# A change to a kernel

A Trainium2 kernel in Tile for eight cores. Each change is traced through the code before it is run; then its result is given, and at the end why.

## The reference

~~~python
import numpy as np
import jax
import jax.numpy as jnp
def _softmax(x, axis=-1):
    return jax.nn.softmax(x, axis=axis)
def _gelu(x):
    return jax.nn.gelu(x, approximate=True)
def _silu(x):
    return jax.nn.silu(x)
def _sigmoid(x):
    return jax.nn.sigmoid(x)
def _layernorm(x, axis=-1, eps=1e-05):
    m = jnp.mean(x, axis=axis, keepdims=True)
    v = jnp.var(x, axis=axis, keepdims=True)
    return (x - m) / jnp.sqrt(v + eps)
def _scatter_add(tgt, idx, src, axis=0):
    return tgt.at[idx].add(src)
def _segment_sum(src, seg, n):
    return jax.ops.segment_sum(src, seg, n)
kernel_name = 'mk_metaformer_d1_conv_nhwc256_r4_10b186'
def setup_float32(seed: int=0):
    np.random.seed(seed)
    _w = jnp.asarray
    def _rec_inputs():
        import jax
        import jax.numpy as jnp
        _gk = jax.random.key(0)
        x = -0.000125 + 0.9999 * jax.random.normal(jax.random.fold_in(_gk, 1), (32, 16, 16, 64), jnp.float32)
        return x
    x = _rec_inputs()
    def _L0_conv_setup():
        import jax, jax.numpy as jnp
        import numpy as np
        from jax import lax
        HEADS, DK, DV, WSZ = (8, 32, 32, 8)
        SCALE = DK ** (-0.5)
        def _conv(t, w):
            return lax.conv_general_dilated(t, w, (1, 1), 'SAME', dimension_numbers=('NHWC', 'HWIO', 'NHWC'))
        key = jax.random.key(0)
        ks = jax.random.split(key, 8)
        B, H, W, C = (32, 16, 16, 64)
        s1 = 1.0 / np.sqrt(C)
        s3 = 1.0 / np.sqrt(9 * C)
        return {'x': jax.random.normal(ks[0], (B, H, W, C), jnp.float32), 'w_q': jax.random.normal(ks[1], (1, 1, C, DK * HEADS), jnp.float32) * s1, 'w_k': jax.random.normal(ks[2], (1, 1, C, DK * HEADS), jnp.float32) * s1, 'w_v': jax.random.normal(ks[3], (1, 1, C, DV * HEADS), jnp.float32) * s1, 'w_local': jax.random.normal(ks[4], (3, 3, DV * HEADS, DV * HEADS), jnp.float32) * s3, 'b_local': jnp.zeros((DV * HEADS,), jnp.float32), 'w_out': jax.random.normal(ks[5], (1, 1, DV * HEADS, C), jnp.float32) * s1, 'b_out': jnp.zeros((C,), jnp.float32)}
    _L0_conv_all = _L0_conv_setup()
    _L0_conv_in = {k: v for k, v in _L0_conv_all.items() if k in ('w_q', 'w_k', 'w_v', 'w_local', 'b_local', 'w_out', 'b_out')}
    del _L0_conv_all
    def _L0_ffn_setup():
        import jax, jax.numpy as jnp
        import numpy as np
        TOP_K = 2
        key = jax.random.key(0)
        ks = jax.random.split(key, 4)
        B, L, D, H, E = (8, 1024, 64, 256, 8)
        s = 0.02
        return {'x': jax.random.normal(ks[0], (B, L, D), jnp.float32), 'Wg': jax.random.normal(ks[1], (D, E), jnp.float32) * s, 'bg': jnp.zeros((E,), jnp.float32), 'W1': jax.random.normal(ks[2], (E, D, H), jnp.float32) * s, 'b1': jnp.zeros((E, H), jnp.float32), 'W2': jax.random.normal(ks[3], (E, H, D), jnp.float32) * s, 'b2': jnp.zeros((E, D), jnp.float32)}
    _L0_ffn_all = _L0_ffn_setup()
    _L0_ffn_in = {k: v for k, v in _L0_ffn_all.items() if k in ('Wg', 'bg', 'W1', 'b1', 'W2', 'b2')}
    del _L0_ffn_all
    return {'x': x, 'L0_conv_w_q': _L0_conv_in['w_q'], 'L0_conv_w_k': _L0_conv_in['w_k'], 'L0_conv_w_v': _L0_conv_in['w_v'], 'L0_conv_w_local': _L0_conv_in['w_local'], 'L0_conv_b_local': _L0_conv_in['b_local'], 'L0_conv_w_out': _L0_conv_in['w_out'], 'L0_conv_b_out': _L0_conv_in['b_out'], 'L0_ffn_Wg': _L0_ffn_in['Wg'], 'L0_ffn_bg': _L0_ffn_in['bg'], 'L0_ffn_W1': _L0_ffn_in['W1'], 'L0_ffn_b1': _L0_ffn_in['b1'], 'L0_ffn_W2': _L0_ffn_in['W2'], 'L0_ffn_b2': _L0_ffn_in['b2']}
def reference_float32(x, L0_conv_w_q, L0_conv_w_k, L0_conv_w_v, L0_conv_w_local, L0_conv_b_local, L0_conv_w_out, L0_conv_b_out, L0_ffn_Wg, L0_ffn_bg, L0_ffn_W1, L0_ffn_b1, L0_ffn_W2, L0_ffn_b2):
    import jax
    import jax.numpy as jnp
    def _L0_conv_ref(x, w_q, w_k, w_v, w_local, b_local, w_out, b_out):
        import jax, jax.numpy as jnp
        import numpy as np
        from jax import lax
        HEADS, DK, DV, WSZ = (8, 32, 32, 8)
        SCALE = DK ** (-0.5)
        def _conv(t, w):
            return lax.conv_general_dilated(t, w, (1, 1), 'SAME', dimension_numbers=('NHWC', 'HWIO', 'NHWC'))
        B, H, W, C = x.shape
        nx, ny = (H // WSZ, W // WSZ)
        q = _conv(x, w_q)
        k = _conv(x, w_k)
        v = _conv(x, w_v)
        local_out = _conv(v, w_local) + b_local
        def to_windows(t, d):
            t = t.reshape(B, nx, WSZ, ny, WSZ, HEADS, d)
            return t.transpose(0, 1, 3, 5, 2, 4, 6).reshape(B * nx * ny, HEADS, WSZ * WSZ, d)
        qw, kw, vw = (to_windows(q, DK), to_windows(k, DK), to_windows(v, DV))
        dots = jnp.einsum('bhid,bhjd->bhij', qw, kw) * SCALE
        attn = jax.nn.softmax(dots, axis=-1)
        out = jnp.einsum('bhij,bhjd->bhid', attn, vw)
        out = out.reshape(B, nx, ny, HEADS, WSZ, WSZ, DV)
        out = out.transpose(0, 1, 4, 2, 5, 3, 6).reshape(B, H, W, HEADS * DV)
        out = out + local_out
        out = _conv(out, w_out) + b_out
        return out
    def _L0_ffn_ref(x, Wg, bg, W1, b1, W2, b2):
        import jax, jax.numpy as jnp
        import numpy as np
        TOP_K = 2
        B, L, D = x.shape
        E = W1.shape[0]
        xf = x.reshape(-1, D)
        gate_logits = xf @ Wg + bg
        top_w, top_i = jax.lax.top_k(gate_logits, TOP_K)
        top_w = jax.nn.softmax(top_w, axis=-1)
        w_dense = jnp.sum(jax.nn.one_hot(top_i, E, dtype=xf.dtype) * top_w[..., None], axis=1)
        out = jnp.zeros_like(xf)
        for e in range(E):
            h = jax.nn.gelu(xf @ W1[e] + b1[e], approximate=False)
            out = out + w_dense[:, e:e + 1] * (h @ W2[e] + b2[e])
        return out.reshape(B, L, D)
    def _gn(v, G=32, eps=1e-05):
        B_, H_, W_, C_ = v.shape
        g = v.reshape(B_, H_, W_, G, C_ // G)
        m = jnp.mean(g, axis=(1, 2, 4), keepdims=True)
        s = jnp.var(g, axis=(1, 2, 4), keepdims=True)
        return ((g - m) / jnp.sqrt(s + eps)).reshape(v.shape)
    def _ln_c(v, eps=1e-06):
        m = jnp.mean(v, axis=-1, keepdims=True)
        s = jnp.var(v, axis=-1, keepdims=True)
        return (v - m) / jnp.sqrt(s + eps)
    def _ln_t(v, eps=1e-05):
        m = jnp.mean(v, axis=-1, keepdims=True)
        s = jnp.var(v, axis=-1, keepdims=True)
        return (v - m) / jnp.sqrt(s + eps)
    def _to_tokens(v):
        B_, H_, W_, C_ = v.shape
        return v.reshape(B_, H_ * W_, C_)
    def _from_tokens(t, like):
        return t.reshape(like.shape)
    x = x + _L0_conv_ref(_ln_c(x), L0_conv_w_q, L0_conv_w_k, L0_conv_w_v, L0_conv_w_local, L0_conv_b_local, L0_conv_w_out, L0_conv_b_out)
    t = _to_tokens(x)
    t = t + _L0_ffn_ref(_ln_t(t), L0_ffn_Wg, L0_ffn_bg, L0_ffn_W1, L0_ffn_b1, L0_ffn_W2, L0_ffn_b2)
    x = _from_tokens(t, x)
    return x
_drawn_inputs = setup_float32
def setup_float32(seed=0):
    import zlib
    import numpy as np
    out = dict(_drawn_inputs(seed))
    spreads = {'L0_conv_b_local': (0.0, 0.1),
     'L0_conv_b_out': (0.0, 0.34),
     'L0_ffn_bg': (0.0, 0.654),
     'L0_ffn_b1': (0.0, 0.8),
     'L0_ffn_b2': (0.0, 0.492)}
    factors = {'L0_ffn_Wg': 3.725, 'L0_ffn_W1': 8.0, 'L0_ffn_W2': 8.0}
    for name, (base, spread) in spreads.items():
        noise = np.random.default_rng([zlib.crc32(name.encode()), seed]).standard_normal(out[name].shape)
        drawn = base * np.exp(spread * noise) if base else spread * noise
        out[name] = jnp.asarray(drawn.astype(out[name].dtype))
    for name, factor in factors.items():
        out[name] = (out[name] * factor).astype(out[name].dtype)
    return out
def setup_inputs():
    return {k: jnp.asarray(v).astype(jnp.bfloat16) for k, v in setup_float32(0).items()}
def reference(**inputs):
    out = reference_float32(**{k: v.astype(jnp.float32) for k, v in inputs.items()})
    return jax.tree.map(lambda v: v.astype(jnp.bfloat16), out)
~~~

## The kernel

This version passes the check below.

~~~python
from concourse import mybir
from concourse.libnrt import (
    PhysicalAddress,
    get_dma_mask_from_physical,
    logical_to_physical_core_id,
)
F32, BF, FH = mybir.dt.float32, mybir.dt.bfloat16, mybir.dt.float16
AF, ALU, AX = mybir.ActivationFunctionType, mybir.AluOpType, mybir.AxisListType
PHYS = lambda k, node=0: logical_to_physical_core_id(k, node, trn_type="TRN2")
def input_shard_spec():
    return {"x": (("core_a", "core_b", "hbm"), None, None, None)}
def send_to_root(tc, cc, sem, recv, slot_of, src, first):
    total = sum(
        bin(get_dma_mask_from_physical(PHYS(r), PHYS(0))).count("1") for r in range(1, 8)
    )
    for arm in tc.SwitchCoreId([mybir.EngineType.Pool], n=512):
        r = arm.logical % 8
        if r == 0:
            if first:
                cc.wait_entry_barrier(synchronizes=[recv])
            cc.wait_inc(sem, total, acquire=[recv])
            continue
        root = PHYS(arm.logical - r, arm.node_id_4)
        pa = PhysicalAddress.from_phys(root, node_id=arm.node_id_4)
        cc.remote_dma(
            slot_of(r), src, remote_sem=sem, pid=pa.pnc, routing_id=pa.rid,
            dma_engine_mask=get_dma_mask_from_physical(arm.pa.phys, root),
        )
def kernel(tc, ins, outs):
    from contextlib import ExitStack
    with ExitStack() as es:
        es.enter_context(tc.manual_schedule())
        build(tc, ins, outs, es)
def build(tc, ins, outs, es):
    nc = tc.nc
    V, S, G, T = nc.vector, nc.scalar, nc.gpsimd, nc.tensor
    flat = lambda a: a.rearrange("b h w c -> (b h w) c")
    xv = flat(ins["x"][:, :, :, :]).rearrange("(h p t) c -> h p t c", h=2, t=4)
    ov = flat(outs[0][:, :, :, :]).rearrange("(r h p t) c -> h p r (t c)", r=8, h=2, t=4)
    cp = es.enter_context(tc.tile_pool(name="const", bufs=1))
    wk = es.enter_context(tc.tile_pool(name="work", bufs=2))
    sm = es.enter_context(tc.tile_pool(name="small", bufs=4))
    pb = es.enter_context(tc.psum_pool(name="pbig", bufs=1))
    med = lambda i, shape, dt=F32: pb.tile(shape, dt, name=f"med{i}", tag=f"med{i}")
    big = lambda i: pb.tile([128, 2, 512], F32, name=f"big{i}", tag=f"big{i}")
    x = [cp.tile([128, 4, 64], BF, name=f"x{h}") for h in range(2)]
    nc.sync.dma_start(out=x[0][:], in_=xv[0])
    nc.scalar.dma_start(out=x[1][:], in_=xv[1])
    wq = cp.tile([64, 256], BF, name="wq")
    wk_ = cp.tile([128, 256], BF, name="wk_")
    wv = cp.tile([64, 256], BF, name="wv")
    sq = lambda k: ins[k][:, :, :, :].rearrange("a b i o -> (a b i) o")
    nc.sync.dma_start(out=wq[:], in_=sq("L0_conv_w_q"))
    nc.scalar.dma_start(out=wk_[64:128, :], in_=sq("L0_conv_w_k"))
    nc.sync.dma_start(out=wv[:], in_=sq("L0_conv_w_v"))
    wl = cp.tile([128, 2, 9, 256], BF, name="wl")
    wlv = ins["L0_conv_w_local"][:, :, :, :].rearrange("a b (k i) o -> k i (a b) o", k=2)
    for k in range(2):
        nc.sync.dma_start(out=wl[:, k], in_=wlv[k])
    wo = cp.tile([128, 2, 64], BF, name="wo")
    nc.sync.dma_start(out=wo[:], in_=sq("L0_conv_w_out").rearrange("(g p) o -> p g o", p=128))
    wop = cp.tile([128, 2, 64], BF, name="wop")
    wopv = sq("L0_conv_w_out").rearrange("(g s q) o -> g q s o", g=2, s=2)
    for g in range(2):
        nc.sync.dma_start(out=wop[64 * g:64 * g + 64], in_=wopv[g])
    w1 = cp.tile([128, 8, 256], BF, name="w1")
    nc.sync.dma_start(out=w1[0:64], in_=ins["L0_ffn_W1"][:, :, :].rearrange("e d h -> d e h"))
    wg = cp.tile([65, 8], BF, name="wg")
    nc.sync.dma_start(out=wg[0:64], in_=ins["L0_ffn_Wg"][:, :])
    w2 = cp.tile([128, 8, 2, 64], BF, name="w2")
    nc.sync.dma_start(out=w2[:], in_=ins["L0_ffn_W2"][:, :, :].rearrange("e (k p) d -> p (e k) d", p=128))
    bl = cp.tile([128, 2], BF, name="bl")
    bo = cp.tile([1, 64], BF, name="bo")
    b2r = cp.tile([32, 64], BF, name="b2r")
    idb = cp.tile([128, 128], BF, name="idb")
    G.memset(idb[:], 1.0)
    G.affine_select(out=idb[:], in_=idb[:], pattern=[[-1, 128]], compare_op=ALU.is_equal,
                    fill=0.0, base=0, channel_multiplier=1)
    mhalf = cp.tile([128, 4], F32, name="mhalf")
    G.memset(mhalf[:], -0.5)
    xpad = cp.tile([128, 4, 18, 18], FH, name="xpad")
    G.memset(xpad[:], 0.0)
    wrm = cp.tile([128, 512], BF, name="wrm")
    V.memset(wrm[:], 0.0)
    ones = cp.tile([128, 128], FH, name="ones")
    V.memset(ones[:], 1.0)
    vs = [cp.tile([128, 4, 8, 33], FH, name=f"vs{h}") for h in range(2)]
    for h in range(2):
        V.memset(vs[h][:, :, :, 32:33], 1.0)
    recv = [cp.tile([128, 7, 256], BF, name=f"recv{h}") for h in range(2)]
    V.memset(recv[0][:], 0.0)
    idh = cp.tile([128, 128], FH, name="idh")
    V.tensor_copy(idh[:], idb[:])
    S.copy(recv[1][:], wrm[:, 0:256].unsqueeze(1).broadcast_to([128, 7, 256]))
    selc = cp.tile([128, 2, 8], F32, name="selc")
    selk = cp.tile([128, 8, 64], BF, name="selk")
    wc = cp.tile([128, 2, 3, 64], FH, name="wc")
    xa = [cp.tile([128, 512], FH, name=f"xa{h}") for h in range(2)]
    def spin(ps, n, cols=512):
        for _ in range(n):
            T.matmul(out=ps, lhsT=wrm[:, 0:128], rhs=wrm[:, 0:cols], start=True, stop=True, skip_group_check=True)
    xc, xn = {}, {}
    def norm_stats(key, src, eps):
        st = sm.tile([128, 4, 6], F32, name="st")
        mv = sm.tile([128, 4, 2], F32, name="mv")
        rstd = sm.tile([128, 4], F32, name="rstd")
        for t in range(4):
            V.bn_stats(out=st[:, t], in_=src[:, t])
        for t in range(4):
            V.bn_aggr(out=mv[:, t], in_=st[:, t])
        V.tensor_scalar(out=rstd[:], in0=mv[:, :, 1], scalar1=eps, scalar2=None, op0=ALU.add)
        G.tensor_tensor(out=rstd[:], in0=rstd[:], in1=mhalf[:], op=ALU.pow)
        c = wk.tile([128, 4, 64], F32, name="xc")
        V.tensor_tensor(out=c[:], in0=src[:], in1=mv[:, :, 0:1].broadcast_to([128, 4, 64]), op=ALU.subtract)
        xc[key] = c, rstd
    def norm_apply(key):
        c, rstd = xc[key]
        n = wk.tile([128, 4, 64], FH, name="xn")
        V.tensor_tensor(out=n[:], in0=c[:], in1=rstd[:].unsqueeze(2).broadcast_to([128, 4, 64]), op=ALU.mult)
        xn[key] = n
    wvT = cp.tile([128, 2, 64], BF, name="wvT")
    aT = cp.tile([128, 2, 9, 64], FH, name="aT")
    def fold_wv(slot):
        pv = med(slot, [128, 2, 64], BF)
        for k in range(2):
            T.transpose(out=pv[:, k], in_=wv[:, 128 * k:128 * k + 128], identity=idb[0:64, 0:64])
        S.copy(wvT[:], pv[:])
    pas = {}
    def fold_a(slot, part, warm=0):
        pa = pas[part] = med(slot, [128, 8, 64])
        spin(pa[:].rearrange("p u c -> p (u c)"), warm)
        for u in range(8 * part, min(18, 8 * part + 8)):
            oh, tap = divmod(u, 9)
            for k in range(2):
                T.matmul(out=pa[:, u % 8], lhsT=wl[:, k, tap, 128 * oh:128 * oh + 128],
                         rhs=wvT[:, k], start=k == 0, stop=k == 1, skip_group_check=True)
    def fold_ae(part, copy):
        lo, hi = 8 * part, min(18, 8 * part + 8)
        copy(aT[:].rearrange("p o k c -> p (o k) c")[:, lo:hi], pas[part][:, 0:hi - lo])
    def fold_b(slot):
        pw = pas["b"] = med(slot, [128, 2, 3, 64])
        for tap in range(9):
            dr, dc = divmod(tap, 3)
            dst = pw[0:64, 0, dc] if dr == 0 else pw[64:128, dr - 1, dc]
            for oh in range(2):
                T.matmul(out=dst, lhsT=aT[:, oh, tap], rhs=wo[:, oh], start=oh == 0, stop=oh == 1)
    def fold_be(copy):
        copy(wc[64:128], pas["b"][64:128])
        copy(wc[0:64, 0], pas["b"][0:64, 0])
    blb = cp.tile([128, 2, 128], BF, name="blb")
    qs = [cp.tile([128, 2, 512], FH, name=f"qs{h}") for h in range(2)]
    ks = [cp.tile([128, 2, 512], FH, name=f"ks{h}") for h in range(2)]
    xw = [cp.tile([128, 512], FH, name=f"xw{h}") for h in range(2)]
    def transposes(slot, h, copy):
        px = med(slot, [128, 4, 128], FH)
        for t in range(4):
            T.transpose(out=px[0:64, t], in_=xn[h][:, t], identity=idh[:])
            T.transpose(out=px[64:128, t], in_=xn[h][:, t], identity=idh[:])
        copy(xw[h][:].rearrange("c (w n r g t) -> c w r n g t", w=4, n=2, r=8, g=2),
             px[:].rearrange("c t (w r n g) -> c w r n g t", w=4, r=8, n=2))
    def pad(h):
        for b in range(2):
            for lo, r in ((0, 1), (64, 0)):
                for n in range(2):
                    G.tensor_copy(
                        xpad[lo:lo + 64, 2 * h + b, r:r + 16, 1 + 8 * n:9 + 8 * n].rearrange("c (m r) w -> c m r w", m=2),
                        xw[h][lo:lo + 64].rearrange("c (b m n r w) -> c b n m r w", b=2, m=2, n=2, r=8)[:, b, n])
    pqk = {}
    def q_mm(h, banks):
        for g in range(2):
            T.matmul(out=banks[g], lhsT=wq[:, 128 * g:128 * g + 128], rhs=xw[h][0:64, :], start=True, stop=True)
        pqk[h, 0] = banks
    def k_mm(slot, h):
        pqk[h, 1] = pk = big(slot)
        for g in range(2):
            T.matmul(out=pk[:, g], lhsT=wk_[64:128, 128 * g:128 * g + 128], rhs=xw[h][64:128, :], start=True, stop=True)
    def q_out(h, g):
        S.mul(qs[h][:, g], pqk[h, 0][g], 32.0 ** -0.5)
    def k_out(h, copy, lo=0, hi=2):
        copy(ks[h][:, lo:hi], pqk[h, 1][:, lo:hi])
    pvs = {}
    def v_mm(slot, h):
        pvv = pvs[h] = big(slot)
        for wp in range(4):
            for ny in range(2):
                T.matmul(out=pvv[64 * ny:64 * ny + 64, wp // 2, 256 * (wp % 2):256 * (wp % 2) + 256],
                         lhsT=xw[h][0:64, 128 * wp + 64 * ny:128 * wp + 64 * ny + 64],
                         rhs=wv[:], start=True, stop=True)
    def v_out(h, copy, lo=0, hi=2):
        copy(vs[h][:, 2 * lo:2 * hi, :, 0:32], pvs[h][:, lo:hi].rearrange("p a (w h d) -> p (a w) h d", w=2, d=32))
    def win(a, r, g, wp, ny):
        return a[32 * r:32 * r + 32, g, 128 * wp + 64 * ny:128 * wp + 64 * ny + 64]
    def scores(ps, rr, lhs, rhs, mT=None):
        for g in range(2):
            for wp in range(4):
                c, k = 256 * g + 64 * wp, 4 * g + wp
                if mT is not None:
                    for r in (2 * rr, 2 * rr + 1):
                        for ny in range(2):
                            T.matmul(out=ps[64 * ny:64 * ny + 64, r % 2, c:c + 64],
                                     lhsT=selk[32 * r:32 * r + 32, k], rhs=mT[32 * r:32 * r + 32, 64 * ny:64 * ny + 64],
                                     start=True, stop=False, tile_position=(32 * r, 64 * ny), skip_group_check=True)
                for r in (2 * rr, 2 * rr + 1):
                    for ny in range(2):
                        T.matmul(out=ps[64 * ny:64 * ny + 64, r % 2, c:c + 64],
                                 lhsT=win(lhs, r, g, wp, ny), rhs=win(rhs, r, g, wp, ny),
                                 start=mT is None, stop=True, skip_group_check=mT is not None)
    sc, mxs, m4s, mTs, pr, ots = {}, {}, {}, {}, {}, {}
    def s_mm(slot, h, rr):
        sc[h, rr] = big(slot)
        scores(sc[h, rr], rr, qs[h], ks[h])
    def row_max(h, rr):
        mx = sm.tile([128, 2, 8], F32, name="mx")
        V.tensor_reduce(out=mx[:], in_=sc[h, rr][:].rearrange("p r (k j) -> p r k j", j=64), axis=AX.X, op=ALU.max)
        m4 = sm.tile([128, 4, 16], BF, name="m4")
        V.tensor_scalar(out=m4[:], in0=mx[:].rearrange("p r k -> p (r k)").unsqueeze(1).broadcast_to([128, 4, 16]),
                        scalar1=-1.0, scalar2=None, op0=ALU.mult)
        m4s[h, rr] = m4
    pmts = {}
    def max_T(slot, h, rr):
        if rr == 0:
            pmts[h] = med(slot, [128, 128], BF)
            mTs[h] = wk.tile([128, 128], BF, name="mT")
        lo = 64 * rr
        T.transpose(out=pmts[h][lo:lo + 64], in_=m4s[h, rr][:].rearrange("p c k -> p (c k)"), identity=idb[:])
    def max_out(h, rr, copy):
        lo = 64 * rr
        copy(mTs[h][lo:lo + 64], pmts[h][lo:lo + 64])
    def expo(h, rr):
        p = wk.tile([128, 2, 2, 4, 64], FH, name=f"p{rr}")
        S.activation(out=p[:].rearrange("p r g w i -> p r (g w i)"), in_=sc[h, rr][:], func=AF.Exp)
        pr[h, rr] = p
    def probs(slot, h, rr, warm=0):
        ps = big(slot)
        spin(ps[:, 0], warm)
        scores(ps, rr, ks[h], qs[h], mTs[h])
        sc[h, rr] = ps
    pos = {}
    def av_mm(slot, h, rr):
        po = big(slot)
        for off in range(2):
            for wl_ in range(2):
                for g in range(2):
                    for r in range(2):
                        for ny in range(2):
                            wh = ny ^ off
                            lo, c = 64 * ny, 33 * (4 * wl_ + 2 * g + r)
                            T.matmul(out=po[lo:lo + 64, wh, c:c + 33],
                                     lhsT=pr[h, rr][lo:lo + 64, r, g, 2 * wh + wl_],
                                     rhs=vs[h][lo:lo + 64, 2 * wh + wl_, 4 * g + 2 * rr + r], start=True, stop=True,
                                     tile_position=(lo, lo))
        pos[h, rr] = po
    def av_out(h, rr):
        pv = pos[h, rr][:, :, 0:264].rearrange("p w (k d) -> p w k d", d=33)
        rc = sm.tile([128, 2, 8], F32, name="rc")
        V.reciprocal(rc[:], pv[:, :, :, 32])
        ot = wk.tile([128, 4, 128], FH, name=f"ot{rr}")
        V.tensor_tensor(out=ot[:].rearrange("p (a b) (k d) -> p a (b k) d", a=2, d=32), in0=pv[:, :, :, 0:32],
                        in1=rc[:].unsqueeze(3).broadcast_to([128, 2, 8, 32]), op=ALU.mult)
        ots[h, rr] = ot
    pts, os_ = {}, {}
    def untoken(slot, h, rr):
        if rr == 0:
            os_[h] = wk.tile([128, 2, 512], FH, name="o")
        if slot == 2:
            if rr == 0:
                pts[h] = pb.tile([128, 2, 8, 128], FH, name="big2", tag="big2")
            pt = pts[h, rr] = pts[h][:, rr, 0:4]
        else:
            pt = pts[h, rr] = med(slot, [128, 4, 128], FH)[:]
        for wp in range(4):
            T.transpose(out=pt[:, wp].rearrange("p (r n c) -> p n r c", r=8, n=2),
                        in_=ots[h, rr][:, wp], identity=idh[:])
    def untoken_out(h, rr, copy):
        copy(os_[h][:, rr], pts[h, rr].rearrange("p w i -> p (w i)"))
    cT = [cp.tile([128, 256], FH, name=f"cT{h}") for h in range(2)]
    pcs = {}
    def conv(slot, h, warm=0):
        pc = pcs[h] = med(slot, [128, 256])
        spin(pc[:], warm, 256)
        for grp in range(2):
            for dc in range(3):
                for b in range(2):
                    T.matmul(out=pc[64 * b:64 * b + 64].rearrange("c (r w) -> c r w", r=16), lhsT=wc[:, grp, dc],
                             rhs=xpad[:, 2 * h + b, grp:grp + 16, dc:dc + 16],
                             start=grp == 0 and dc == 0, stop=grp == 1 and dc == 2, skip_group_check=True)
    def conv_out(h, copy):
        copy(cT[h][:], pcs[h][:])
    x2s, accp = {}, {}
    def project_a(slot, h):
        acc = accp[h] = med(slot, [128, 4, 64])
        for g in range(2):
            T.matmul(out=acc[:], lhsT=blb[:, g], rhs=wo[:, g].unsqueeze(1).broadcast_to([128, 4, 64]),
                     start=g == 0, stop=False, skip_group_check=True)
        T.matmul(out=acc[:], lhsT=ones[0:1, :], rhs=bo[:].unsqueeze(1).broadcast_to([1, 4, 64]),
                 start=False, stop=False, skip_group_check=True)
        for t in range(4):
            for b in range(2):
                lo = 64 * b
                T.matmul(out=acc[lo:lo + 64, t], lhsT=cT[h][lo:lo + 64, t::4], rhs=idh[lo:lo + 64, lo:lo + 64],
                         start=False, stop=False, skip_group_check=True)
    def project_b(h):
        acc = accp[h]
        for rr in range(2):
            for t in range(4):
                T.matmul(out=acc[:, t], lhsT=os_[h][:, rr, t::4], rhs=wop[:, rr], start=False, stop=rr == 1, skip_group_check=True)
        x2 = x2s[h] = cp.tile([128, 4, 64], F32, name=f"x2{h}")
        V.tensor_tensor(out=x2[:], in0=acc[:], in1=x[h][:], op=ALU.add)
    b2b = cp.tile([32, 4, 64], FH, name="b2b")
    def build_b2():
        G.tensor_copy(b2b[:], b2r[:].unsqueeze(1).broadcast_to([32, 4, 64]))
        G.affine_select(out=b2b[:], in_=b2b[:], pattern=[[-8, 4], [0, 64]], compare_op=ALU.is_ge,
                        fill=0.0, base=0, channel_multiplier=1)
        G.affine_select(out=b2b[:], in_=b2b[:], pattern=[[8, 4], [0, 64]], compare_op=ALU.is_ge,
                        fill=0.0, base=7, channel_multiplier=-1)
    def ffn_in(slot, h):
        px = med(slot, [64, 4, 128], FH)
        for t in range(4):
            T.transpose(out=px[:, t], in_=xn[2 + h][:, t], identity=idh[:])
        V.tensor_copy(xa[h][0:64, :], px[:].rearrange("c t p -> c (t p)"))
    gt = {}
    bc8 = lambda a: a.unsqueeze(2).broadcast_to([128, 4, 8])
    def gates_a(slot, h):
        pg = med(slot, [128, 4, 8])
        for t in range(4):
            T.matmul(out=pg[:, t], lhsT=xa[h][0:65, 128 * t:128 * t + 128], rhs=wg[:], start=True, stop=True)
        lg = sm.tile([128, 4, 8], F32, name="lg")
        V.tensor_copy(lg[:], pg[:])
        top = sm.tile([128, 4, 8], F32, name="top")
        for t in range(4):
            V.max(out=top[:, t], in_=lg[:, t])
        d = sm.tile([128, 4], F32, name="d")
        V.tensor_tensor(out=d[:], in0=top[:, :, 0], in1=top[:, :, 1], op=ALU.subtract)
        m1 = sm.tile([128, 4, 8], F32, name="m1")
        m2 = sm.tile([128, 4, 8], F32, name="m2")
        V.tensor_tensor(out=m1[:], in0=lg[:], in1=bc8(top[:, :, 0]), op=ALU.is_ge)
        V.tensor_tensor(out=m2[:], in0=lg[:], in1=bc8(top[:, :, 1]), op=ALU.is_ge)
        gt[h] = d, m1, m2
    def gates_b(h):
        d, m1, m2 = gt[h]
        th = sm.tile([128, 4], F32, name="th")
        S.activation(out=th[:], in_=d[:], func=AF.Tanh, scale=0.5)
        w2nd = sm.tile([128, 4], F32, name="w2nd")
        V.tensor_scalar(out=w2nd[:], in0=th[:], scalar1=-0.5, scalar2=0.5, op0=ALU.mult, op1=ALU.add)
        V.tensor_tensor(out=m1[:], in0=m1[:], in1=bc8(th[:]), op=ALU.mult)
        V.tensor_tensor(out=m2[:], in0=m2[:], in1=bc8(w2nd[:]), op=ALU.mult)
        w = sm.tile([128, 4, 8], F32, name="w")
        V.tensor_tensor(out=w[:], in0=m1[:], in1=m2[:], op=ALU.add)
        wh = sm.tile([128, 4, 8], FH, name="wh")
        V.tensor_copy(wh[:], w[:])
        gt[h] = w, wh
    acc = {}
    def gates_c(slot, h):
        pt = med(slot, [32, 128], FH)
        T.transpose(out=pt[:], in_=gt[h][1][:].rearrange("p t e -> p (t e)"), identity=idh[:])
        wT = sm.tile([32, 128], FH, name="wT")
        V.tensor_copy(wT[:], pt[:])
        gt[h] = gt[h][0], wT
    def gates_d(slot, h):
        pb2 = med(slot, [128, 4, 64])
        T.matmul(out=pb2[:].rearrange("p t c -> p (t c)"), lhsT=gt[h][1][:], rhs=b2b[:].rearrange("p t c -> p (t c)"),
                 start=True, stop=True)
        acc[h] = cp.tile([128, 4, 64], F32, name=f"acc{h}")
        V.tensor_tensor(out=acc[h][:], in0=pb2[:], in1=x2s[h][:], op=ALU.add)
    Sc, Vc = S.copy, V.tensor_copy
    pq0 = big(0)
    spin(pq0[:, 0], 9)
    G.memset(w1[64:128].rearrange("p e h -> p (e h)").bitcast(mybir.dt.uint32), 0)
    norm_stats(0, x[0], 1e-6)
    norm_stats(1, x[1], 1e-6)
    norm_apply(0)
    fold_wv(0)
    transposes(1, 0, Sc)
    norm_apply(1)
    for b in range(2):
        V.tensor_tensor(out=selc[:, b], in0=idb[:, 40 * b:40 * b + 8], in1=idb[:, 64 + 40 * b:72 + 40 * b], op=ALU.add)
    V.tensor_tensor(out=selc[:, 0], in0=selc[:, 0], in1=selc[:, 1], op=ALU.add)
    V.tensor_copy(selk[:], selc[:, 0].unsqueeze(2).broadcast_to([128, 8, 64]))
    G.dma_start(out=bl[:], in_=ins["L0_conv_b_local"][:].rearrange("(g p) -> p g", p=128), allow_slow_non_contiguous=True)
    G.dma_start(out=bo[:], in_=ins["L0_conv_b_out"][:].rearrange("(o c) -> o c", o=1))
    G.memset(wc[0:64, 1], 0.0)
    spin(pq0[:, 0], 2)
    q_mm(0, [pq0[:, 0], pq0[:, 1]])
    k_mm(1, 0)
    q_out(0, 0)
    q_out(0, 1)
    k_out(0, Vc)
    transposes(0, 1, Sc)
    pad(0)
    v_mm(2, 0)
    fold_a(1, 0, 1)
    fold_ae(0, Sc)
    s_mm(0, 0, 0)
    row_max(0, 0)
    s_mm(1, 0, 1)
    q_mm(1, [med(0, [128, 512])[:], med(1, [128, 512])[:]])
    q_out(1, 0)
    q_out(1, 1)
    v_out(0, Sc, 0, 1)
    k_mm(0, 1)
    max_T(0, 0, 0)
    max_out(0, 0, Sc)
    v_out(0, Sc, 1, 2)
    k_out(1, Sc)
    row_max(0, 1)
    fold_a(1, 1, 1)
    fold_ae(1, Vc)
    probs(2, 0, 0)
    max_T(0, 0, 1)
    max_out(0, 1, Sc)
    expo(0, 0)
    s_mm(0, 1, 0)
    probs(1, 0, 1)
    expo(0, 1)
    row_max(1, 0)
    fold_a(1, 2)
    fold_ae(2, Vc)
    pad(1)
    av_mm(2, 0, 0)
    max_T(0, 1, 0)
    max_out(1, 0, Sc)
    s_mm(0, 1, 1)
    fold_b(1)
    fold_be(Sc)
    av_out(0, 0)
    av_mm(1, 0, 1)
    conv(1, 0, 1)
    conv_out(0, Sc)
    untoken(2, 0, 0)
    untoken_out(0, 0, Sc)
    av_out(0, 1)
    row_max(1, 1)
    V.tensor_copy(blb[:], bl[:].unsqueeze(2).broadcast_to([128, 2, 128]))
    for h in range(2):
        G.memset(xa[h][64:128, :], 0.0)
        G.memset(xa[h][64:65, :], 1.0)
    G.dma_start(out=w1[64:65], in_=ins["L0_ffn_b1"][:, :].rearrange("(o e) h -> o e h", o=1))
    G.dma_start(out=wg[64:65], in_=ins["L0_ffn_bg"][:].rearrange("(o e) -> o e", o=1))
    for t in range(4):
        G.dma_start(out=b2r[8 * t:8 * t + 8], in_=ins["L0_ffn_b2"][:, :])
    build_b2()
    untoken(2, 0, 1)
    untoken_out(0, 1, Sc)
    probs(1, 1, 0)
    expo(1, 0)
    project_a(1, 0)
    project_b(0)
    max_T(0, 1, 1)
    max_out(1, 1, Sc)
    v_mm(2, 1)
    v_out(1, Sc)
    norm_stats(2, x2s[0], 1e-5)
    probs(0, 1, 1, 1)
    expo(1, 1)
    av_mm(1, 1, 0)
    norm_apply(2)
    av_out(1, 0)
    conv(0, 1)
    conv_out(1, Vc)
    units = [(h, e) for h in range(2) for e in range(8)]
    ph, ht, obs = {}, {}, {}
    def hidden(u, first=True):
        h, e = units[u]
        if first:
            ph[u] = big((2, 1, 0)[u % 3])
        for k in range(2):
            T.matmul(out=ph[u][:, k], lhsT=w1[:, e, 128 * k:128 * k + 128], rhs=xa[h][:], start=True, stop=True)
    def send(h):
        obf = obs[h][:].rearrange("p t c -> p (t c)")
        send_to_root(tc, cc, cc.sems[h], recv[h][:], lambda r: recv[h][:, r - 1], obf, h == 0)
        nc.sync.dma_start(out=ov[h][:, 0], in_=obf)
        nc.sync.dma_start(out=ov[h][:, 1:8], in_=recv[h][:])
    pys, side = {}, {}
    def out_mm(u):
        h, e = units[u]
        py = pys[u] = med(0, [128, 4, 64])
        for t in range(4):
            for k in range(2):
                T.matmul(out=py[:, t], lhsT=ht[u][:, k, 128 * t:128 * t + 128], rhs=w2[:, e, k],
                         start=k == 0, stop=k == 1)
    def combine(u):
        h, e = units[u]
        py = pys.pop(u)
        yw = wk.tile([128, 4, 64], F32, name=f"yw{e % 2}")
        V.tensor_tensor(out=yw[:], in0=py[:], in1=gt[h][0][:, :, e:e + 1].broadcast_to([128, 4, 64]), op=ALU.mult)
        if e < 5:
            G.tensor_tensor(out=acc[h][:], in0=acc[h][:], in1=yw[:], op=ALU.add)
        elif e == 5:
            side[h] = yw
        elif e == 6:
            V.tensor_tensor(out=yw[:], in0=yw[:], in1=side[h][:], op=ALU.add)
            V.tensor_tensor(out=yw[:], in0=yw[:], in1=acc[h][:], op=ALU.add)
            side[h] = yw
        else:
            obs[h] = cp.tile([128, 4, 64], BF, name=f"ob{h}")
            V.tensor_tensor(out=obs[h][:], in0=yw[:], in1=side[h][:], op=ALU.add)
    def gelu(u):
        ht[u] = wk.tile([128, 2, 512], FH, name="ht")
        S.activation(out=ht[u][:], in_=ph[u][:], func=AF.Gelu)
    ph[0] = big(2)
    spin(ph[0][:, 0], 3)
    ffn_in(1, 0)
    spin(ph[0][:, 0], 1)
    hidden(0, False)
    gates_a(1, 0)
    av_mm(0, 1, 1)
    av_out(1, 1)
    hidden(1)
    gelu(0)
    gates_b(0)
    untoken(1, 1, 0)
    untoken_out(1, 0, Vc)
    hidden(2)
    gelu(1)
    out_mm(0)
    hidden(3)
    untoken(1, 1, 1)
    untoken_out(1, 1, Vc)
    gates_c(1, 0)
    gates_d(1, 0)
    combine(0)
    gelu(2)
    out_mm(1)
    hidden(4)
    project_a(1, 1)
    project_b(1)
    combine(1)
    norm_stats(3, x2s[1], 1e-5)
    cc = es.enter_context(tc.collective(
        replica_groups=[list(range(8))], shared_outs=[r[:] for r in recv], sems=2))
    gelu(3)
    out_mm(2)
    hidden(5)
    combine(2)
    norm_apply(3)
    gelu(4)
    out_mm(3)
    hidden(6)
    ffn_in(1, 1)
    combine(3)
    gelu(5)
    out_mm(4)
    hidden(7)
    gates_a(1, 1)
    combine(4)
    gelu(6)
    gates_b(1)
    out_mm(5)
    hidden(8)
    combine(5)
    gelu(7)
    gates_c(1, 1)
    out_mm(6)
    hidden(9)
    gates_d(1, 1)
    combine(6)
    for u in range(8, 16):
        gelu(u)
        out_mm(u - 1)
        if u + 2 < 16:
            hidden(u + 2)
        combine(u - 1)
        if u == 11:
            send(0)
    out_mm(15)
    combine(15)
    send(1)
~~~

## The check

Each version is built for the chip and then run in the instruction-level simulator with its race detector on. The run must end, and the outputs must be finite and agree with the reference within bounds. A version can fail by a data race, a semaphore race, a deadlock, NaN or inf, wrong values, a read of memory that it has not written, or a refusal by the build. The simulator fills memory that was never written with NaN and refuses most reads of bytes that still belong to an earlier tile. Tile gives a tile its slot at its first write; tiles of one tag take their slots in the order in which the code first writes them, while other ready work may be reordered; a deadlock over slots is found when the kernel is built.

## Change 1, to the kernel above

~~~diff
--- before.py
+++ after.py
@@ -137,8 +137,9 @@
     def fold_ae(part, copy):
         lo, hi = 8 * part, min(18, 8 * part + 8)
         copy(aT[:].rearrange("p o k c -> p (o k) c")[:, lo:hi], pas[part][:, 0:hi - lo])
-    def fold_b(slot):
+    def fold_b(slot, warm=0):
         pw = pas["b"] = med(slot, [128, 2, 3, 64])
+        spin(pw[:].rearrange("p a b c -> p (a b c)"), warm, 384)
         for tap in range(9):
             dr, dc = divmod(tap, 3)
             dst = pw[0:64, 0, dc] if dr == 0 else pw[64:128, dr - 1, dc]
@@ -170,8 +171,9 @@
         for g in range(2):
             T.matmul(out=banks[g], lhsT=wq[:, 128 * g:128 * g + 128], rhs=xw[h][0:64, :], start=True, stop=True)
         pqk[h, 0] = banks
-    def k_mm(slot, h):
+    def k_mm(slot, h, warm=0):
         pqk[h, 1] = pk = big(slot)
+        spin(pk[:, 0], warm)
         for g in range(2):
             T.matmul(out=pk[:, g], lhsT=wk_[64:128, 128 * g:128 * g + 128], rhs=xw[h][64:128, :], start=True, stop=True)
     def q_out(h, g):
@@ -179,8 +181,9 @@
     def k_out(h, copy, lo=0, hi=2):
         copy(ks[h][:, lo:hi], pqk[h, 1][:, lo:hi])
     pvs = {}
-    def v_mm(slot, h):
+    def v_mm(slot, h, warm=0):
         pvv = pvs[h] = big(slot)
+        spin(pvv[:, 0], warm)
         for wp in range(4):
             for ny in range(2):
                 T.matmul(out=pvv[64 * ny:64 * ny + 64, wp // 2, 256 * (wp % 2):256 * (wp % 2) + 256],
@@ -206,8 +209,9 @@
                                  lhsT=win(lhs, r, g, wp, ny), rhs=win(rhs, r, g, wp, ny),
                                  start=mT is None, stop=True, skip_group_check=mT is not None)
     sc, mxs, m4s, mTs, pr, ots = {}, {}, {}, {}, {}, {}
-    def s_mm(slot, h, rr):
+    def s_mm(slot, h, rr, warm=0):
         sc[h, rr] = big(slot)
+        spin(sc[h, rr][:, 0], warm)
         scores(sc[h, rr], rr, qs[h], ks[h])
     def row_max(h, rr):
         mx = sm.tile([128, 2, 8], F32, name="mx")
@@ -236,8 +240,9 @@
         scores(ps, rr, ks[h], qs[h], mTs[h])
         sc[h, rr] = ps
     pos = {}
-    def av_mm(slot, h, rr):
+    def av_mm(slot, h, rr, warm=0):
         po = big(slot)
+        spin(po[:, 0], warm)
         for off in range(2):
             for wl_ in range(2):
                 for g in range(2):
@@ -287,25 +292,27 @@
     def conv_out(h, copy):
         copy(cT[h][:], pcs[h][:])
     x2s, accp = {}, {}
-    def project_a(slot, h):
+    xb = [cp.tile([128, 4, 64], F32, name=f"xb{h}") for h in range(2)]
+    def fold_bias(slot, copy):
+        pbias = med(slot, [128, 64])
+        for g in range(2):
+            T.matmul(out=pbias[:], lhsT=blb[:, g], rhs=wo[:, g], start=g == 0, stop=False)
+        T.matmul(out=pbias[:], lhsT=ones[0:1, :], rhs=bo[:], start=False, stop=True)
+        bias = cp.tile([128, 64], F32, name="bias")
+        copy(bias[:], pbias[:])
+        for h in range(2):
+            G.tensor_tensor(out=xb[h][:], in0=x[h][:], in1=bias[:].unsqueeze(1).broadcast_to([128, 4, 64]), op=ALU.add)
+    def project(slot, h):
         acc = accp[h] = med(slot, [128, 4, 64])
-        for g in range(2):
-            T.matmul(out=acc[:], lhsT=blb[:, g], rhs=wo[:, g].unsqueeze(1).broadcast_to([128, 4, 64]),
-                     start=g == 0, stop=False, skip_group_check=True)
-        T.matmul(out=acc[:], lhsT=ones[0:1, :], rhs=bo[:].unsqueeze(1).broadcast_to([1, 4, 64]),
-                 start=False, stop=False, skip_group_check=True)
-        for t in range(4):
-            for b in range(2):
-                lo = 64 * b
+        for t in range(4):
+            for lo in (0, 64):
                 T.matmul(out=acc[lo:lo + 64, t], lhsT=cT[h][lo:lo + 64, t::4], rhs=idh[lo:lo + 64, lo:lo + 64],
-                         start=False, stop=False, skip_group_check=True)
-    def project_b(h):
-        acc = accp[h]
-        for rr in range(2):
-            for t in range(4):
+                         start=True, stop=False, skip_group_check=True)
+            for rr in range(2):
                 T.matmul(out=acc[:, t], lhsT=os_[h][:, rr, t::4], rhs=wop[:, rr], start=False, stop=rr == 1, skip_group_check=True)
+    def project_out(h):
         x2 = x2s[h] = cp.tile([128, 4, 64], F32, name=f"x2{h}")
-        V.tensor_tensor(out=x2[:], in0=acc[:], in1=x[h][:], op=ALU.add)
+        V.tensor_tensor(out=x2[:], in0=accp[h][:], in1=xb[h][:], op=ALU.add)
     b2b = cp.tile([32, 4, 64], FH, name="b2b")
     def build_b2():
         G.tensor_copy(b2b[:], b2r[:].unsqueeze(1).broadcast_to([32, 4, 64]))
@@ -349,7 +356,7 @@
         wh = sm.tile([128, 4, 8], FH, name="wh")
         V.tensor_copy(wh[:], w[:])
         gt[h] = w, wh
-    acc = {}
+    acc, zs = {}, {}
     def gates_c(slot, h):
         pt = med(slot, [32, 128], FH)
         T.transpose(out=pt[:], in_=gt[h][1][:].rearrange("p t e -> p (t e)"), identity=idh[:])
@@ -360,8 +367,8 @@
         pb2 = med(slot, [128, 4, 64])
         T.matmul(out=pb2[:].rearrange("p t c -> p (t c)"), lhsT=gt[h][1][:], rhs=b2b[:].rearrange("p t c -> p (t c)"),
                  start=True, stop=True)
-        acc[h] = cp.tile([128, 4, 64], F32, name=f"acc{h}")
-        V.tensor_tensor(out=acc[h][:], in0=pb2[:], in1=x2s[h][:], op=ALU.add)
+        z = zs[h] = cp.tile([128, 4, 64], F32, name=f"z{h}")
+        V.tensor_tensor(out=z[:], in0=pb2[:], in1=x2s[h][:], op=ALU.add)
     Sc, Vc = S.copy, V.tensor_copy
     pq0 = big(0)
     spin(pq0[:, 0], 9)
@@ -422,6 +429,7 @@
     s_mm(0, 1, 1)
     fold_b(1)
     fold_be(Sc)
+    V.tensor_copy(blb[:], bl[:].unsqueeze(2).broadcast_to([128, 2, 128]))
     av_out(0, 0)
     av_mm(1, 0, 1)
     conv(1, 0, 1)
@@ -429,8 +437,8 @@
     untoken(2, 0, 0)
     untoken_out(0, 0, Sc)
     av_out(0, 1)
+    fold_bias(1, Sc)
     row_max(1, 1)
-    V.tensor_copy(blb[:], bl[:].unsqueeze(2).broadcast_to([128, 2, 128]))
     for h in range(2):
         G.memset(xa[h][64:128, :], 0.0)
         G.memset(xa[h][64:65, :], 1.0)
@@ -443,8 +451,8 @@
     untoken_out(0, 1, Sc)
     probs(1, 1, 0)
     expo(1, 0)
-    project_a(1, 0)
-    project_b(0)
+    project(1, 0)
+    project_out(0)
     max_T(0, 1, 1)
     max_out(1, 1, Sc)
     v_mm(2, 1)
@@ -481,87 +489,94 @@
     def combine(u):
         h, e = units[u]
         py = pys.pop(u)
-        yw = wk.tile([128, 4, 64], F32, name=f"yw{e % 2}")
+        if e == 0:
+            yw = acc[h] = cp.tile([128, 4, 64], F32, name=f"acc{h}")
+        else:
+            yw = wk.tile([128, 4, 64], F32, name=f"yw{e % 2}")
         V.tensor_tensor(out=yw[:], in0=py[:], in1=gt[h][0][:, :, e:e + 1].broadcast_to([128, 4, 64]), op=ALU.mult)
-        if e < 5:
+        if 0 < e < 5:
             G.tensor_tensor(out=acc[h][:], in0=acc[h][:], in1=yw[:], op=ALU.add)
         elif e == 5:
+            V.tensor_tensor(out=yw[:], in0=yw[:], in1=zs[h][:], op=ALU.add)
             side[h] = yw
         elif e == 6:
-            V.tensor_tensor(out=yw[:], in0=yw[:], in1=side[h][:], op=ALU.add)
-            V.tensor_tensor(out=yw[:], in0=yw[:], in1=acc[h][:], op=ALU.add)
-            side[h] = yw
-        else:
+            V.tensor_tensor(out=side[h][:], in0=side[h][:], in1=yw[:], op=ALU.add)
+            V.tensor_tensor(out=side[h][:], in0=side[h][:], in1=acc[h][:], op=ALU.add)
+        elif e == 7:
             obs[h] = cp.tile([128, 4, 64], BF, name=f"ob{h}")
             V.tensor_tensor(out=obs[h][:], in0=yw[:], in1=side[h][:], op=ALU.add)
     def gelu(u):
         ht[u] = wk.tile([128, 2, 512], FH, name="ht")
         S.activation(out=ht[u][:], in_=ph[u][:], func=AF.Gelu)
     ph[0] = big(2)
-    spin(ph[0][:, 0], 3)
+    spin(ph[0][:, 0], 6)
     ffn_in(1, 0)
-    spin(ph[0][:, 0], 1)
     hidden(0, False)
-    gates_a(1, 0)
     av_mm(0, 1, 1)
     av_out(1, 1)
+    gates_a(1, 0)
     hidden(1)
-    gelu(0)
-    gates_b(0)
     untoken(1, 1, 0)
     untoken_out(1, 0, Vc)
     hidden(2)
-    gelu(1)
+    gelu(0)
+    gates_b(0)
+    hidden(3)
     out_mm(0)
-    hidden(3)
+    combine(0)
     untoken(1, 1, 1)
     untoken_out(1, 1, Vc)
+    gelu(1)
+    hidden(4)
+    out_mm(1)
+    combine(1)
+    project(1, 1)
+    project_out(1)
+    norm_stats(3, x2s[1], 1e-5)
+    gelu(2)
+    hidden(5)
+    out_mm(2)
+    combine(2)
     gates_c(1, 0)
-    gates_d(1, 0)
-    combine(0)
-    gelu(2)
-    out_mm(1)
-    hidden(4)
-    project_a(1, 1)
-    project_b(1)
-    combine(1)
-    norm_stats(3, x2s[1], 1e-5)
     cc = es.enter_context(tc.collective(
         replica_groups=[list(range(8))], shared_outs=[r[:] for r in recv], sems=2))
     gelu(3)
-    out_mm(2)
-    hidden(5)
-    combine(2)
+    hidden(6)
+    out_mm(3)
+    combine(3)
+    gates_d(1, 0)
     norm_apply(3)
     gelu(4)
-    out_mm(3)
-    hidden(6)
+    hidden(7)
     ffn_in(1, 1)
-    combine(3)
+    out_mm(4)
+    combine(4)
     gelu(5)
-    out_mm(4)
-    hidden(7)
+    hidden(8)
+    out_mm(5)
+    combine(5)
     gates_a(1, 1)
-    combine(4)
     gelu(6)
     gates_b(1)
-    out_mm(5)
-    hidden(8)
-    combine(5)
+    hidden(9)
+    out_mm(6)
+    combine(6)
     gelu(7)
+    hidden(10)
+    out_mm(7)
+    combine(7)
     gates_c(1, 1)
-    out_mm(6)
-    hidden(9)
+    gelu(8)
+    hidden(11)
+    out_mm(8)
+    combine(8)
     gates_d(1, 1)
-    combine(6)
-    for u in range(8, 16):
+    for u in range(9, 16):
         gelu(u)
-        out_mm(u - 1)
-        if u + 2 < 16:
-            hidden(u + 2)
-        combine(u - 1)
+        if u + 3 < 16:
+            hidden(u + 3)
+        out_mm(u)
+        combine(u)
         if u == 11:
             send(0)
-    out_mm(15)
-    combine(15)
     send(1)
~~~

### Trace

1. Inventory.
 - `fold_b`, `k_mm`, `v_mm`, `s_mm`, `av_mm` gain `warm=0` and a `spin` into their own PSUM tile.
 - `project_a`/`project_b` become `fold_bias` (tag med1, new tiles `bias`, `xb0`, `xb1`), `project` and `project_out`.
 - `gates_d` writes `z{h}` instead of `acc{h}`; `zs` is a new dict.
 - `combine` makes `acc{h}` from expert 0 and adds `z` at e==5.
 - The `blb` copy moves up, and `fold_bias(1, Sc)` comes after `av_out(0, 1)`.
 - The FFN schedule is reordered: `hidden(u+3)` now precedes `out_mm(u)`, and `combine(u)` follows it.
 - `send(0)` stays at u == 11.

2. Do the new spins write anything? No changed call passes `warm`, so `range(0)` issues nothing. The added slice `pw[:].rearrange("p a b c -> p (a b c)")` is still evaluated; [128,2,3,64] flattens to 384, which is legal. The only spin count that grows is `spin(ph[0][:, 0], 6)`, and `hidden(0, False)` then overwrites that bank with `start=True`.

3. Are the `fold_bias` sources written first? `bl` and `bo` are loaded by `G.dma_start` just after `selk`, and `wo` near the top. `V.tensor_copy(blb[:], bl[:]...)` now follows `fold_be(Sc)`, before `fold_bias`. `ones` is memset at the top.
 Shapes: `blb[:, g]` is [128,128] and `wo[:, g]` is [128,64], giving [128,64]. The K=1 product `ones[0:1, :]` with `bo[:]` adds the output bias. One group: start at g==0, stop at the third matmul, all on the same 64 columns. The result is b_local·w_out + b_out on every partition, the bias the old `project_a` added.

4. Is the `xb` addition legal on the Pool engine? `bias` is an SBUF F32 tile copied from PSUM by ScalarE, so `G.tensor_tensor` has no PSUM operand; the Trainium skill's PSUM page forbids GpSimd there. Inputs are BF and F32, output F32, computed in fp32. Both `xb[h]` are written before `project_out(0)` reads `xb[0]`, and Tile adds the semaphore for that RAW dependency.

5. Does `fold_bias` close a cycle on the queues? The previous med1 tile is conv's `pcs[0]`, read by `conv_out(0, Sc)`.
 - PE order: conv, untoken(2,0,0), fold_bias, untoken(2,0,1).
 - ACT order: fold_be, conv_out, untoken_out(0,0), bias copy.
 - untoken(2,0,0) needs `ots[0,0]` and the release of big2, both from `av_out(0, 0)` on V, which follows only the `blb` copy and earlier work.
 Pool waits for `bias`, then runs `xb` and the `xa` memsets. Nothing before `bias` on any queue needs those. Every edge points to earlier code.

6. Does the new `start=True` in `project` wipe sums still accumulating? For t=0, lo=0 clears and writes quadrants 0 and 1, and lo=64 clears and writes quadrants 2 and 3. Then rr=0 and rr=1 add onto `acc[:, 0]` on all 128 partitions, where the bits are set in those columns.
 t=1 clears the bank's bits again, per the PSUM page's zero region. Column block 0 already has all three contributions, and only bits are cleared, not data. t=3 runs the same way and nothing returns to t=0..2. The old order, conv for all t and then rr, would have broken with such starts; the new t-outer nest puts every addition of a block before the next clear.
 The lo=0 and lo=64 matmuls use different row tiles but disjoint quadrants, and the matmuls that follow are full-array, another tiling mode, so no two row tiles of one tiling mode write the same bank and quadrant.

7. Does the moved residual add up? `x2 = conv + attention + xb`, with xb = x + bias. The old value had the same terms. FFN: `z = gate·b2 + x2`; `acc` = experts 0–4; side = e5 + z, then + e6 + acc; e7 adds side. Every term appears once.

8. Are `acc`, `yw` and `side` safe over their slots? e=0 writes `acc{h}` in the const pool, a new tag for each h. Tag yw1 gets e=1,3,5,7 with two slots: e=5 takes e=1's slot after the Pool add has read it, and e=7 takes e=3's. `side` is e=5's tile, live through e=7; the next claim on its slot is h=1, e=1, after e=7's V read. Tag yw0 gets 2,4,6. The e==6 read of `acc` waits on Pool's e==4 add.

9. Is `zs` available? `gates_d(1, 0)` stands after `combine(3)` and before `combine(5)`. `gates_d(1, 1)` stands after `combine(8)`, and zs[1] is read at u=13. `gt[0][0]` is set by `gates_b(0)` before `combine(0)`; `gates_c` keeps element 0, so later combines see the same `w`. For h=1, `gates_b(1)` precedes `combine(8)`.

10. Big-bank rotation, first trips. ph0 is in big2. `av_mm(0,1,1)` takes big0 after `expo(1,1)`; `av_out(1,1)` releases it. hidden(1) takes big1 after `av_out(1,0)`; hidden(2) takes big0. hidden(3) takes big2 and needs gelu(0), which needs only hidden(0) and an ht slot. Then out_mm(0) takes med0 after `conv_out(1, Vc)`.
 gelu(2) needs ht slot 0, freed by out_mm(0), which PE issues before hidden(5). hidden(5) needs gelu(2). No loop.
 Middle, u=9: gelu(9) needs out_mm(7), issued earlier; hidden(12) needs gelu(9); out_mm(9) needs combine(8) for med0. Last: u=12 issues hidden(15), u=13..15 issue none. The units written are 0..11 before the loop and 12..15 in it, each once, before its gelu.

11. med1 in the middle of the schedule. Order: ffn_in, gates_a, untoken(1,1,0), untoken(1,1,1), project, gates_c, gates_d, ffn_in(1,1), gates_a(1,1), gates_c, gates_d. Releases are V copies or adds in that same order.
 Does V stall on one behind PE? V: ffn_in copy, av_out(1,1), gates_a, untoken_out(1,0), gates_b, combine(0), untoken_out(1,1), combine(1), project_out(1). PE issues out_mm(0) before untoken(1,1,1) and out_mm(1) before project. The `tanh` on ACT follows gelu(0), which needs no V result later than itself. The orders agree.

12. Is `xa[1]` written before hidden(8)? hidden(8) follows `ffn_in(1, 1)` in program order, whose V copy fills rows 0–63; the Pool memsets filled 64–127 long before. `norm_apply(3)` precedes it, and its rstd comes from the Pool pow after `project_out(1)`.

13. Sends. obs[0] is made at combine(7), before `send(0)` at u == 11; obs[1] at combine(15). The root's Pool queue may block at `wait_inc` before the u=12 add, but senders need nothing from the root after its entry barrier. The bodies of `send` and `send_to_root` are unchanged.

14. Space: the new tiles are about 4.3 KiB per partition, and the large ones (wl 9 KiB, qs/ks 8 KiB, recv 7 KiB) leave the total far below 208 KiB. PSUM tags are still med0, med1 and three two-bank bigs: 8 banks.

15. Weighing. No fault found. The riskiest new access is the repeated `start=True` in `project`, closed by `for rr in range(2)` being inside the t loop. Second is the slot order of ht, big and med0, which traces without a cycle. A builder limit on the mixed-dtype Pool add remains a small doubt. The forecast is a pass.

Verdict before the run: it passes the check (chance of passing: 90 in 100).

### Result

The version passed the check.

## Why change 1 passed

A near version gave wrong values:

~~~text
AssertionError: relative error 8.709964e-01 > 2e-2
assert 0.870996446152447 < 0.02
~~~

From that version to this one:

~~~diff
--- before.py
+++ after.py
@@ -306,10 +306,8 @@
         acc = accp[h] = med(slot, [128, 4, 64])
         for t in range(4):
-            for b in range(2):
-                lo = 64 * b
+            for lo in (0, 64):
                 T.matmul(out=acc[lo:lo + 64, t], lhsT=cT[h][lo:lo + 64, t::4], rhs=idh[lo:lo + 64, lo:lo + 64],
                          start=True, stop=False, skip_group_check=True)
-        for rr in range(2):
-            for t in range(4):
+            for rr in range(2):
                 T.matmul(out=acc[:, t], lhsT=os_[h][:, rr, t::4], rhs=wop[:, rr], start=False, stop=rr == 1, skip_group_check=True)
     def project_out(h):
~~~

`project` is where this change could most easily have broken. All four column blocks of `acc` share one PSUM bank, and the change gives `start=True` to the conv matmuls of every `t`, where the old `project_a` put `start=g == 0` on a bias matmul covering the whole tile. The rule comes from the Trainium skill's PSUM page: a `first_mm` matmul clears the `has_written` bits, not the data, over the whole 2 KiB bank in the quadrants it writes. A later matmul without it overwrites where the bit is clear.

Here `for rr in range(2)` sits inside `for t in range(4)`. Block `t` gets its conv term and both `os_` terms before block `t+1` clears the bits. After that nothing accumulates into block `t`, and its data stays.

The near version ran the conv matmuls of all four `t` first, then `rr` outside `t`. After the start at `t` = 3, the bits of blocks 0 to 2 were clear. So `rr` = 0 overwrote their conv term and `rr` = 1 added to that. Only block 3 kept conv. The bad `x2` goes on into the FFN, and the run gave "relative error 8.709964e-01 > 2e-2". The other line that differs, `for lo in (0, 64)`, only respells `lo = 64 * b`. `skip_group_check=True` stands in both versions, and the near version failed by values, not by a refusal.

The trace in hindsight. The forecast was right, and step 6 decided it: it names the bank-wide clear and says that the order conv for all `t`, then `rr`, would break. The near version is that order.

Step 13 is false: "The root's Pool queue may block at `wait_inc`". By default `cc.wait_inc` executes nothing and holds no engine; the core's later accesses to `recv` wait, so `wait_inc` does not hold the root's Pool add at u = 12. Its conclusion stands.

The pass settles for the simulator the doubt about the mixed-dtype Pool add in `fold_bias` and the slot order of `ht`, the bigs and `med0`. No step rested on left-out lines.

To carry over. When accumulation groups that share a PSUM bank each get their own `start=True`, check that every group finishes all its additions before the next start in that bank and quadrant, because on trn2 that start clears the bits of the whole bank.
